# A change to a kernel

A Trainium2 kernel in raw Bass. Each change is traced through the code before it is run; then its result is given, and at the end why.

## The inputs

From the reference program:

~~~python
kernel_name = 'mk_conv_preact_d1_conv_nhwc128_r4_3df941'
_drawn_inputs = setup_inputs
def setup_inputs(seed: int=0):
    np.random.seed(seed)
    _w = jnp.asarray
    def _rec_inputs():
        import jax
        import jax.numpy as jnp
        _gk = jax.random.key(seed)
        x = -0.0003957 + 1 * jax.random.normal(jax.random.fold_in(_gk, 1), (32, 56, 56, 32), jnp.float32)
        return x
    x = _rec_inputs()
    def _L0_conv_setup():
        import jax, jax.numpy as jnp
        import numpy as np
        M_FILTERS = 5
        key = jax.random.key(seed)
        ks = jax.random.split(key, 5)
        X = jax.random.normal(ks[0], (32, 56, 56, 32), dtype=jnp.float32)
        W = jax.random.normal(ks[1], (3, 3, 32, 32), dtype=jnp.float32) * 0.1
        beta = jax.random.normal(ks[2], (3,), dtype=jnp.float32)
        v = jax.random.normal(ks[3], (3,), dtype=jnp.float32) * 0.1
        bias = jax.random.normal(ks[4], (3,), dtype=jnp.float32) * 0.1
        return {'X': X, 'W': W, 'beta': beta, 'v': v, 'bias': bias, 'stride': 1}
    _L0_conv_all = _L0_conv_setup()
    _L0_conv_in = {k: v for k, v in _L0_conv_all.items() if k in ('W', 'beta', 'v', 'bias')}
    del _L0_conv_all
    return {'x': x, 'L0_conv_W': _L0_conv_in['W'], 'L0_conv_beta': _L0_conv_in['beta'], 'L0_conv_v': _L0_conv_in['v'], 'L0_conv_bias': _L0_conv_in['bias']}
def setup_inputs(seed=0):
    import zlib
    import numpy as np
    out = dict(_drawn_inputs(seed))
    spreads = {}
    factors = {'L0_conv_bias': 34.0}
    for name, (base, spread) in spreads.items():
        noise = np.random.default_rng([zlib.crc32(name.encode()), seed]).standard_normal(out[name].shape)
        drawn = base * np.exp(spread * noise) if base else spread * noise
        out[name] = jnp.asarray(drawn.astype(out[name].dtype))
    for name, factor in factors.items():
        out[name] = (out[name] * factor).astype(out[name].dtype)
    return out
~~~

## The kernel

This version passes the check below. Parts that the changes do not touch are left out, as marked.

~~~python
from contextlib import ExitStack
import concourse.bass as bass
from concourse import mybir
FP32 = mybir.dt.float32
FP16 = mybir.dt.float16
ALU = mybir.AluOpType
ACT = mybir.ActivationFunctionType
AX = mybir.AxisListType
IMAGES, H, W, C = 32, 56, 56, 32
TAPS = 3
N_ACT = 3
M_FIL = 5
PAIRS = IMAGES // 2
ROWS = 2 * H
G = 4
BLOCKS = W // G
POS = BLOCKS * ROWS
HP = H + 2
BLK = 2 * HP
CHUNKS = 4
CB = [4, 4, 4, 2]
CO = [4, 4, 4, 3]
BANK = 512
UNROLL = 4
AHEAD = 3
GRID = 2.0 ** 9
LO_SCALE = 2.0 ** 10
# ... lines 28 to 33 stand in the diff
        def sb(name, shape, dt=FP32):
            return ctx.enter_context(nc.sbuf_tensor(name, shape, dt))
        def ps(name, shape):
            return ctx.enter_context(nc.psum_tensor(name, shape, FP32))
        def sem(name):
            return ctx.enter_context(nc.semaphore(name))
        x_nat = [sb(f"x_nat{i}", [ROWS, W * C]) for i in range(UNROLL)]
        y_nat = [sb(f"y_nat{i}", [ROWS, W * C]) for i in range(2)]
        x_ch = [sb(f"x_ch{i}", [128, 2, BLOCKS, H]) for i in range(2)]
        signs = [sb(f"signs{i}", [128, N_ACT, BLOCKS, 2, H], FP16) for i in range(2)]
        part1 = sb("part1", [128, POS], FP16)
        part2 = sb("part2", [128, POS], FP16)
        part3 = sb("part3", [128, POS], FP16)
        part4 = sb("part4", [128, POS], FP16)
        half_hi = sb("half_hi", [128, POS], FP16)
        s_even = [sb(f"s_even{i}", [128, 2, BLOCKS * BLK], FP16) for i in range(2)]
        s_odd = [sb(f"s_odd{i}", [128, 2, (BLOCKS + 1) * BLK], FP16) for i in range(2)]
        y_ch = [sb(f"y_ch{i}", [128, 4 * ROWS]) for i in range(2)]
        raw_stats = [sb(f"raw_stats{i}", [128, 2, 2, 6]) for i in range(2)]
        lane_stats = [sb(f"lane_stats{i}", [128, 2, 3]) for i in range(2)]
        spread_stats = [sb(f"spread_stats{i}", [128, G, 6]) for i in range(2)]
        moments = [sb(f"moments{i}", [128, 2, 2]) for i in range(2)]
        var_eps = sb("var_eps", [128, 2])
        root = sb("root", [128, 2])
        inv_root = sb("inv_root", [128, 2])
        twice_dev = sb("twice_dev", [128, 2])
        neg_thr = [sb(f"neg_thr{i}", [128, N_ACT, 2]) for i in range(2)]
        ident = sb("ident", [128, 128])
        own_group = sb("own_group", [128, G])
        same_ch = sb("same_ch", [128, G, C])
        same_ch_row = sb("same_ch_row", [128, C])
        wait_carrier = sb("wait_carrier", [128, 2, 2])
        opening = sb("opening", [128, 8])
        ones = sb("ones", [128, 128])
        eps_col = sb("eps_col", [128, 1])
        params = sb("params", [128, 3, N_ACT])
        magn = sb("magn", [128, N_ACT])
        pick = sb("pick", [128, 2, N_ACT])
        order = sb("order", [128, 2, N_ACT])
        tmp = sb("tmp", [128, 9, N_ACT])
# ... lines 74 to 89 stand in the diff
        y_const = sb("y_const", [128, 1])
        x_ps = [ps(f"x_ps{i}", [128, BANK]) for i in range(2)]
        conv_ps = [ps(f"conv_ps{i}", [128, BANK]) for i in range(2)]
        y_ps = [ps(f"y_ps{i}", [128, BANK]) for i in range(2)]
        stat_ps = ps("stat_ps", [128, BANK])
        w_ps = ps("w_ps", [128, BANK])
        x_loaded = [sem(f"x_loaded{i}") for i in range(UNROLL)]
        x_transposed = sem("x_transposed")
        x_copied = [sem(f"x_copied{i}") for i in range(2)]
        lanes_ready = sem("lanes_ready")
        gathered = sem("gathered")
        moments_ready = sem("moments_ready")
        root_ready = sem("root_ready")
        thr_ready = sem("thr_ready")
        signed = sem("signed")
        hi_made, lo_made = sem("hi_made"), sem("lo_made")
        shifted_hi = [sem(f"shifted_hi{i}") for i in range(2)]
        shifted_lo = [sem(f"shifted_lo{i}") for i in range(2)]
        conv_done = sem("conv_done")
        y_scaled = [sem(f"y_scaled{i}") for i in range(2)]
        y_transposed = sem("y_transposed")
        y_added = [sem(f"y_added{i}") for i in range(2)]
        y_stored = [sem(f"y_stored{i}") for i in range(2)]
        ident_zero, ident_ready = sem("ident_zero"), sem("ident_ready")
        same_ch_ready = sem("same_ch_ready")
# ... lines 115 to 120 stand in the diff
        w_summed = sem("w_summed")
        w_var_ready = sem("w_var_ready")
# ... lines 123 to 131 stand in the diff
        out_pairs = out.rearrange("(n a) h w c -> n (a h) (w c)", a=2)
        OPEN = 1
        def place(j, k, depth):
            return k % depth, (UNROLL // depth) * j + k // depth
        def stages(k0):
            return dict(load=k0 + UNROLL < PAIRS and k0 >= 0, bring=k0 + AHEAD < PAIRS,
                        stats=0 <= k0 + 2 < PAIRS, weigh=0 <= k0 + 1 < PAIRS, conv=k0 >= 0)
        HALF = C * 31
        LOOP = 3
        FULL = dict(load=True, bring=True, stats=True, weigh=True, conv=True)
        def main_steps(eng, step):
            with eng.Fori(0, LOOP) as j:
                for k in range(UNROLL):
# ... lines 145 to 154 stand in the diff
        block = ctx.enter_context(nc.Block())
        @block.sync
        def _(sp):
# ... lines 158 to 163 stand in the diff
                    for part, made, shifted in ((0, hi_made, shifted_hi), (1, lo_made, shifted_lo)):
                        sp.wait_ge(made, 4 * j + k + 2)
                        sp.dma_start(s_odd[b][0:64, part, BLK:], s_even[b][64:128, part, :])\
                            .then_inc(shifted[b], 16)
                        sp.dma_start(s_odd[b][64:128, part, 0:BLOCKS * BLK], s_even[b][0:64, part, :])\
                            .then_inc(shifted[b], 16)
                if conv:
                    b, uses = place(j, k, 2)
                    sp.wait_ge(y_added[1], OPEN + 2 * (4 * j + k) + 1)
                    sp.dma_start(out_pairs[4 * j + k][:, 0:HALF], y_nat[b][:, 0:HALF]).then_inc(y_stored[b], 16)
                    sp.wait_ge(y_added[1], OPEN + 2 * (4 * j + k + 1))
                    if load:
# ... lines 176 to 186 stand in the diff
                               pattern=[[-1, 128]], channel_multiplier=1).then_inc(ident_ready, 1)
# ... lines 188 to 195 stand in the diff
                    return
                r = 4 * j + k + 1
                b, _ = place(j, k + 1, 2)
                if conv:
# ... lines 200 to 206 stand in the diff
                    pool.tensor_scalar(part[:], signs[b][:, n].rearrange("p i a h -> p (i a h)"),
                                       ratio_lo[:, n - 1:n], 1.0, ALU.mult, ALU.mult).then_inc(lo_parts, 1)
                pool.wait_ge(lo_parts, 2 * (r + 1))
# ... lines 210 to 221 stand in the diff
                if c == 0 and not (isinstance(j, int) and 4 * j + q < 2):
                    act.wait_ge(signed, 6 * (4 * j + q - 1))
                act.wait_ge(x_transposed, CHUNKS * (4 * j + q) + c + 1)
                n = CB[c]
                act.activation(x_ch[b][:, :, 4 * c:4 * c + n, :].rearrange("p a i h -> p i a h"),
                               x_ps[c % 2][:, 0:n * ROWS].rearrange("p (i a h) -> p i a h", a=2, h=H),
                               ACT.Copy).then_inc(x_copied[c % 2], 1)
            def sign(j, k, n, a):
                b, _ = place(j, k, 2)
                act.activation(signs[b][:, n, :, a, :], x_ch[b][:, a], ACT.Sign,
                               bias=neg_thr[b][:, n, a:a + 1]).then_inc(signed, 1)
            def take_root(j, k):
                b, _ = place(j, k + 2, 2)
                act.wait_ge(moments_ready, 2 * (4 * j + k + 3))
                act.activation(root[:], moments[b][:, :, 1], ACT.Sqrt, bias=eps_col[:]).then_inc(root_ready, 1)
            def scale_out(j, k, c):
                b = c % 2
                act.wait_ge(conv_done, OPEN + CHUNKS * (4 * j + k) + c + 1)
                act.wait_ge(y_transposed, OPEN + CHUNKS * (4 * j + k) + c - 1 if c else
# ... lines 241 to 245 left out
                act.activation(y_ch[b][:, 0:n], conv_ps[b][:, 0:n], ACT.Copy,
                               scale=y_scale[:]).then_inc(y_scaled[b], 1)
            def step(j, k, load, bring, stats, weigh, conv):
# ... lines 249 to 261 left out
                if stats:
                    act.wait_ge(thr_ready, 3 * (4 * j + k + 3))
                    if not (isinstance(j, int) and 4 * j + k < 0):
                        act.wait_ge(hi_made, 4 * j + k + 1)
# ... lines 266 to 271 left out
                if stats:
                    sign(j, k + 2, 1, 1)
                if conv:
                    scale_out(j, k, 3)
                if bring:
                    copy_in(j, k, 2)
                    copy_in(j, k, 3)
                if stats:
# ... lines 280 to 292 stand in the diff
            done = {"n": 0, "base": 0}
# ... lines 294 to 324 stand in the diff
                link(tt(w_stat[:, 3:4], w_stat[:, 12:13], w_stat[:, 12:13], ALU.mult))
                tt(w_stat[:, 4:5], w_stat[:, 13:14], w_stat[:, 3:4], ALU.subtract).then_inc(w_var_ready, 1)
            def filter_bias():
                dve.wait_ge(w_root_ready, 1)
                dve.wait_ge(w_var_ready, 1)
                link(nc.vector.reciprocal(w_stat[:, 14:15], w_stat[:, 5:6]))
                link(tt(w_stat[:, 14:15], w_stat[:, 14:15], w_stat[:, 4:5], ALU.mult))
                link(tt(w_stat[:, 15:16], w_stat[:, 14:15], w_stat[:, 5:6], ALU.add))
                for m in range(M_FIL):
                    u = -1.0 + m * 2.0 / (M_FIL - 1)
                    stt(w_bias[:, m:m + 1], w_stat[:, 15:16], 0.5 * u, w_stat[:, 12:13],
                        ALU.mult, ALU.subtract).then_inc(w_bias_ready, 1)
# ... lines 337 to 354 left out
            def split_ratios():
                link(ts(tmp[:, 5, 0:1], order[:, 0, 0:1], 0.0, None, ALU.is_equal))
                link(tt(tmp[:, 5, 1:2], tmp[:, 5, 0:1], order[:, 0, 0:1], ALU.add))
                link(nc.vector.reciprocal(tmp[:, 5, 2:3], tmp[:, 5, 1:2]))
                link(ts(tmp[:, 6, 0:2], order[:, 0, 1:3], tmp[:, 5, 2:3], None, ALU.mult))
                link(ts(tmp[:, 7, 0:2], tmp[:, 6, 0:2], GRID, ROUND, ALU.mult, ALU.add))
                link(ts(ratio_hi[:], tmp[:, 7, 0:2], ROUND, 1.0 / GRID, ALU.subtract, ALU.mult))
# ... lines 362 to 416 stand in the diff
                return t.rearrange("p (r h) -> p r h", h=H)
            def add_x(j, k, c):
                b, _ = place(j, k, 2)
                s, _ = place(j, k, UNROLL)
                dve.wait_ge(y_transposed, OPEN + CHUNKS * (4 * j + k) + c + 1)
                lo, hi = max(16 * c - 1, 0), min(16 * c + 15, W)
                off = C if c == 0 else 0
                stt(y_nat[b][:, C * lo:C * hi], y_ps[c % 2][0:ROWS, off:off + C * (hi - lo)],
                    y_const[0:ROWS, :], x_nat[s][:, C * lo:C * hi],
                    ALU.add, ALU.add).then_inc(y_added[c % 2], 1)
            def lane_moments(j, k, half):
                b, _ = place(j, k, 2)
                for i in range(2):
                    dve.wait_ge(x_copied[i], 2 * (4 * j + k) + half + 1)
# ... lines 431 to 509 stand in the diff
                for k in range(UNROLL):
                    step(j, k, **FULL)
                assert done["n"] - start == UNROLL * MARKS_PER_STEP, (done["n"] - start) / UNROLL
            done["base"], done["n"] = 0, start + UNROLL * MARKS_PER_STEP * LOOP
            for k in range(UNROLL):
                step(LOOP, k, **stages(UNROLL * LOOP + k))
        @block.tensor
        def _(pe):
            def bring_in(j, k, c):
                q = k + AHEAD
                s, uses = place(j, q, UNROLL)
                if c == 0:
                    pe.wait_ge(x_loaded[s], 16 * (uses + 1))
                if not (isinstance(j, int) and 4 * j + q == 0 and c < 2):
                    pe.wait_ge(x_copied[c % 2], 2 * (4 * j + q) + c // 2)
                for i in range(CB[c]):
                    blk = 4 * c + i
                    last = nc.tensor.transpose(x_ps[c % 2][:, i * ROWS:(i + 1) * ROWS],
                                               x_nat[s][:, 128 * blk:128 * (blk + 1)], ident[0:ROWS, 0:ROWS])
                last.then_inc(x_transposed, 1)
            def gather_lanes(j, k):
                q = 4 * j + k + 2
                b, _ = place(j, k + 2, 2)
                pe.wait_ge(lanes_ready, q + 1)
                if not (isinstance(j, int) and q == 0):
                    pe.wait_ge(moments_ready, 2 * q)
                nc.tensor.matmul(stat_ps[:, 0:6 * G], same_ch[:].rearrange("p g c -> p (g c)"),
                                 spread_stats[b][:].rearrange("p g s -> p (g s)"),
                                 start=True, stop=True).then_inc(gathered, 1)
            PRODUCTS = [(0, 0), (0, 1), (1, 2)]
            def convolve(j, k, c, stats=False):
                b, uses = place(j, k, 2)
                bank = c % 2
                pe.wait_ge(y_scaled[bank], OPEN + 2 * (4 * j + k) + c // 2)
                even = s_even[b][:].rearrange("p s (r h) -> p s r h", h=HP)
                odd = s_odd[b][:].rearrange("p s (r h) -> p s r h", h=HP)
                for n, (part, kind) in enumerate(PRODUCTS):
# ... lines 547 to 552 left out
                    for t in range(TAPS):
# ... lines 554 to 558 left out
                        last = nc.tensor.matmul(conv_ps[bank][64:128, 0:CB[c] * ROWS], wt,
                                                even[:, part, r0:r0 + 2 * CB[c], t:t + H], start=first, stop=end)
                last.then_inc(conv_done, 1)
            def bring_out(j, k, c):
                bank = c % 2
                pe.wait_ge(y_scaled[bank], OPEN + 2 * (4 * j + k) + c // 2 + 1)
                pe.wait_ge(y_added[bank], OPEN + 2 * (4 * j + k) + c // 2)
                for i in range(CO[c]):
                    p = 128 if i < CB[c] else C
                    last = nc.tensor.transpose(y_ps[bank][0:ROWS, 128 * i:128 * i + p],
                                               y_ch[bank][0:p, i * ROWS:(i + 1) * ROWS], ident[0:p, 0:p])
                last.then_inc(y_transposed, 1)
            def step(j, k, load, bring, stats, weigh, conv):
# ... lines 572 to 579 stand in the diff
                    bring_out(j, k, 0)
                    convolve(j, k, 2)
                if bring:
                    bring_in(j, k, 1)
                if conv:
                    bring_out(j, k, 1)
                    convolve(j, k, 3)
                if bring:
                    bring_in(j, k, 2)
                if conv:
                    bring_out(j, k, 2)
                if bring:
                    bring_in(j, k, 3)
                if conv:
                    bring_out(j, k, 3)
            pe.wait_ge(w_lane_stats, 1)
            pe.wait_ge(consts_ready, 1)
# ... lines 597 to 610 stand in the diff
def kernel(**inputs):
    import numpy as np
    import concourse.bacc as bacc
    from concourse.bass_utils import run_bass_kernel_spmd
# ... lines 615 to 624 left out
~~~

## The check

Each version is built for the chip and then run in the instruction-level simulator with its race detector on. The run must end, and the outputs must be finite and agree with the reference within bounds. A version can fail by a data race, a semaphore race, a deadlock, NaN or inf, wrong values, a read of memory that it has not written, or a refusal by the build. The simulator fills memory that was never written with NaN and refuses most reads of bytes that still belong to an earlier tile. The race detector takes semaphore waits and drains, with what follows from them, as order. Queue order serves between TensorE's matmuls and transposes, except in the row-tile case below; on another engine it does not order a compute instruction's write after an earlier compute instruction's read, whatever the distance. It also counts as data races, when nothing orders them, two engines on one PSUM bank and 32-partition quadrant, reads included; two matmuls from different row tiles of one tiling mode into one bank and quadrant; and two Pool instructions in which different Q7 cores both read or both write the same 16 partitions, the cores being counted from each operand's start partition. A wait on an engine's compute instruction covers its earlier compute instructions. Most reads of SBUF or PSUM bytes last written under another tensor's name are refused, padding included.

## Change 1, to the kernel above

~~~diff
--- before.py
+++ after.py
@@ -28,6 +28,8 @@
 W_SCALE = 2.0 ** 10
 ROUND = 1.5 * 2.0 ** 23
 GN_EPS = 1e-5
+GC = C // 2
+GP = GC * (M_FIL + 1)
 def preact_conv_kernel(nc, x, w, beta, v, bias, out):
     ctx = ExitStack()
     with ctx:
@@ -74,16 +76,20 @@
         ratio_hi = sb("ratio_hi", [128, 2])
         ratio_lo = sb("ratio_lo", [128, 2])
         w_raw = sb("w_raw", [128, TAPS, 2, C])
-        filt = sb("filt", [128, M_FIL + 1, TAPS, 2, C])
-        prod = sb("prod", [96, M_FIL + 1, TAPS, C])
+        filt = sb("filt", [128, TAPS, 2, C, M_FIL + 1])
+        gram_prod = sb("gram_prod", [GP, M_FIL + 1, GC])
         w_stat = sb("w_stat", [128, 16])
         w_bias = sb("w_bias", [128, M_FIL])
-        gram_lane = sb("gram_lane", [96, M_FIL, M_FIL + 1])
+        gram_lane = sb("gram_lane", [GP, M_FIL + 1])
+        gram_spread = sb("gram_spread", [GP, M_FIL, M_FIL + 1])
+        own_filter = sb("own_filter", [GP, M_FIL])
+        same_col = sb("same_col", [GP, GC])
         gram = sb("gram", [128, M_FIL, M_FIL + 1])
         outer = sb("outer", [128, M_FIL, M_FIL + 1])
         neg_row = sb("neg_row", [128, M_FIL, M_FIL + 1])
         alpha = sb("alpha", [128, M_FIL])
-        inv = sb("inv", [128, 4])
+        inv = sb("inv", [128, M_FIL])
+        size = sb("size", [128, 3])
         w_eff = sb("w_eff", [128, TAPS, 2, C])
         w_mm = sb("w_mm", [128, 3, TAPS, 2, C], FP16)
         y_scale = sb("y_scale", [128, 1])
@@ -115,6 +121,7 @@
         pads_ready = sem("pads_ready")
         ratios_ready = sem("ratios_ready")
         params_loaded = sem("params_loaded")
+        bias_loaded = sem("bias_loaded")
         w_loaded = sem("w_loaded")
         consts_ready = sem("consts_ready")
         w_lane_stats = sem("w_lane_stats")
@@ -123,9 +130,13 @@
         w_root_ready = sem("w_root_ready")
         w_bias_ready = sem("w_bias_ready")
         w_signed = sem("w_signed")
+        w_copied = sem("w_copied")
+        corners_zero = sem("corners_zero")
+        gram_made = sem("gram_made")
         gram_lanes = sem("gram_lanes")
         gram_summed = sem("gram_summed")
         w_ready = sem("w_ready")
+        out_terms_ready = sem("out_terms_ready")
         vec = sem("vec")
         lo_parts = sem("lo_parts")
         x_pairs = x.rearrange("(n a) h w c -> n (a h) (w c)", a=2)
@@ -145,10 +156,6 @@
                     step(j, k, **FULL)
             for k in range(UNROLL):
                 step(LOOP, k, **stages(UNROLL * LOOP + k))
-        def program(eng, step):
-            for k in range(-AHEAD, 0):
-                step(0, k, **stages(k))
-            main_steps(eng, step)
         def load_filter(eng, o):
             eng.dma_start(w_raw[C * o:C * (o + TAPS), :, o, :], w.rearrange("a k i o -> (k i) a o"))\
                 .then_inc(w_loaded, 16)
@@ -158,6 +165,7 @@
             load_filter(sp, 0)
             for k in range(UNROLL):
                 sp.dma_start(x_nat[k][:], x_pairs[k]).then_inc(x_loaded[k], 16)
+            sp.dma_start(params[:, 2, :], bias.partition_broadcast(128)).then_inc(bias_loaded, 16)
             def step(j, k, load, bring, stats, weigh, conv):
                 if weigh:
                     b, uses = place(j, k + 1, 2)
@@ -176,11 +184,14 @@
                         s, _ = place(j, k, UNROLL)
                         sp.dma_start(x_nat[s][:], x_pairs[4 * j + k + UNROLL]).then_inc(x_loaded[s], 16)
                     sp.dma_start(out_pairs[4 * j + k][:, HALF:], y_nat[b][:, HALF:]).then_inc(y_stored[b], 16)
-            program(sp, step)
+            step(0, -1, **stages(-1))
+            main_steps(sp, step)
             for b in range(2):
                 sp.wait_ge(y_stored[b], 16 * (OPEN + PAIRS))
         @block.gpsimd
         def _(pool):
+            for i, p in enumerate((beta, v)):
+                pool.dma_start(params[:, i, :], p.partition_broadcast(128)).then_inc(params_loaded, 16)
             pool.memset(ident[:], 0.0).then_inc(ident_zero, 1)
             pool.wait_ge(ident_zero, 1)
             pool.affine_select(out=ident[:], in_=ident[:], compare_op=ALU.not_equal, fill=1.0, base=0,
@@ -188,8 +199,19 @@
             for i, (s, n) in enumerate([(conv_done, 1), (y_transposed, 1), (y_scaled[0], 1), (y_scaled[1], 1),
                                         (y_added[0], 1), (y_added[1], 1), (y_stored[0], 16), (y_stored[1], 16)]):
                 pool.memset(opening[:, i:i + 1], 0.0).then_inc(s, n)
-            for t in (s_odd[0], s_odd[1], s_even[0], s_even[1]):
-                pool.memset(t[:], 0.0).then_inc(pads_ready, 1)
+            for b in range(2):
+                edge = s_even[b][:].rearrange("p s (r h) -> p (s r) h", h=HP)
+                pool.memset(edge[:, :, 0], 0.0).then_inc(pads_ready, 1)
+                pool.memset(edge[:, :, HP - 1], 0.0).then_inc(pads_ready, 1)
+                pool.memset(s_odd[b][:, :, 0:BLK], 0.0).then_inc(pads_ready, 1)
+                pool.memset(s_odd[b][:, :, BLOCKS * BLK:], 0.0).then_inc(pads_ready, 1)
+            pool.wait_ge(w_loaded, 32)
+            pool.tensor_copy(filt[0:96, :, 0, :, M_FIL], w_raw[0:96, :, 0, :]).then_inc(w_copied, 1)
+            pool.wait_ge(w_copied, 1)
+            pool.wait_ge(w_signed, M_FIL)
+            pool.memset(filt[0:C, :, 1, :, 0:M_FIL], 0.0).then_inc(corners_zero, 1)
+            pool.memset(filt[3 * C:4 * C, :, 0, :, 0:M_FIL], 0.0).then_inc(corners_zero, 1)
+            pool.wait_ge(corners_zero, 2)
             pool.wait_ge(ratios_ready, 1)
             def step(j, k, load, bring, stats, weigh, conv):
                 if not weigh:
@@ -200,7 +222,7 @@
                     pool.wait_ge(lo_made, r)
                     pool.wait_ge(conv_done, OPEN + CHUNKS * (r - 1))
                 else:
-                    pool.wait_ge(pads_ready, 4)
+                    pool.wait_ge(pads_ready, 8)
                 for n, part in ((1, part3), (2, part4)):
                     pool.wait_ge(signed, 6 * r + 2 * n)
                     pool.tensor_tensor(wait_carrier[:, n - 1, :], ratio_lo[:], ratio_lo[:], ALU.add)
@@ -210,12 +232,11 @@
                 pool.tensor_tensor(s_even[b][:, 1, :].rearrange("p (r h) -> p r h", h=HP)[:, :, 1:1 + H],
                                    part3[:].rearrange("p (r h) -> p r h", h=H),
                                    part4[:].rearrange("p (r h) -> p r h", h=H), ALU.add).then_inc(lo_made, 1)
-            program(pool, step)
+            step(0, -1, **stages(-1))
+            main_steps(pool, step)
         @block.scalar
         def _(act):
             load_filter(act, 1)
-            for i, p in enumerate((beta, v, bias)):
-                act.dma_start(params[:, i, :], p.partition_broadcast(128)).then_inc(params_loaded, 16)
             def copy_in(j, k, c):
                 q = k + AHEAD
                 b, _ = place(j, q, 2)
@@ -280,13 +301,27 @@
                     sign(j, k + 2, 2, 0)
             act.wait_ge(w_var_ready, 1)
             act.activation(w_stat[:, 5:6], w_stat[:, 4:5], ACT.Sqrt).then_inc(w_root_ready, 1)
-            step(0, -3, **stages(-3))
+            for c in range(CHUNKS):
+                copy_in(0, -3, c)
             act.wait_ge(w_bias_ready, M_FIL)
             for m in range(M_FIL):
-                act.activation(filt[:, m], w_raw[:], ACT.Sign, bias=w_bias[:, m:m + 1]).then_inc(w_signed, 1)
+                act.activation(filt[:, :, :, :, m], w_raw[:], ACT.Sign, bias=w_bias[:, m:m + 1]).then_inc(w_signed, 1)
+            copy_in(0, -2, 0)
+            copy_in(0, -2, 1)
             act.wait_ge(consts_ready, 1)
-            for k in (-2, -1):
-                step(0, k, **stages(k))
+            take_root(0, -2)
+            copy_in(0, -2, 2)
+            copy_in(0, -2, 3)
+            act.wait_ge(thr_ready, 3)
+            for n, a in ((1, 0), (1, 1), (2, 0), (2, 1), (0, 0), (0, 1)):
+                sign(0, 0, n, a)
+            take_root(0, -1)
+            for c in range(CHUNKS):
+                copy_in(0, -1, c)
+            act.wait_ge(thr_ready, 6)
+            for n, a in ((1, 0), (1, 1), (2, 0)):
+                sign(0, 1, n, a)
+            act.wait_ge(out_terms_ready, 1)
             main_steps(act, step)
         @block.vector
         def _(dve):
@@ -294,31 +329,37 @@
             def mark(ins):
                 ins.then_inc(vec, 1)
                 done["n"] += 1
-            def settle():
-                dve.wait_ge(vec, done["base"] + done["n"])
+            def count():
+                return done["n"]
+            def settle(n=None):
+                dve.wait_ge(vec, done["base"] + (done["n"] if n is None else n))
             def link(ins):
                 mark(ins)
                 settle()
             tt, ts, stt = nc.vector.tensor_tensor, nc.vector.tensor_scalar, nc.vector.scalar_tensor_tensor
             nc.vector.memset(w_raw[0:C, :, 1, :], 0.0)
             nc.vector.memset(w_raw[3 * C:4 * C, :, 0, :], 0.0)
-            mark(nc.vector.memset(gram_lane[:], 0.0))
             for i in range(2):
                 mark(nc.vector.memset(lane_stats[i][:], 1.0))
             nc.vector.memset(ones[:], 1.0)
             nc.vector.memset(eps_col[:], GN_EPS).then_inc(consts_ready, 1)
-            dve.wait_ge(ident_ready, 1)
-            mark(nc.vector.reduce_sum(own_group[:], ident[:].rearrange("p (g c) -> p g c", g=G), axis=AX.X))
-            link(nc.vector.reduce_sum(same_ch_row[:], ident[:].rearrange("p (g c) -> p c g", g=G), axis=AX.X))
-            nc.vector.tensor_copy(same_ch[:], same_ch_row[:].unsqueeze(1).broadcast_to([128, G, C]))\
-                .then_inc(same_ch_ready, 1)
+            def masks():
+                dve.wait_ge(ident_ready, 1)
+                mark(nc.vector.reduce_sum(own_group[:], ident[:].rearrange("p (g c) -> p g c", g=G), axis=AX.X))
+                mark(nc.vector.reduce_sum(same_ch_row[:], ident[:].rearrange("p (g c) -> p c g", g=G), axis=AX.X))
+                n = count()
+                col = ident[0:GP, 0:GP].rearrange("p (c m) -> p m c", c=GC)
+                mark(nc.vector.reduce_sum(own_filter[:], col[:, 0:M_FIL], axis=AX.X))
+                mark(nc.vector.reduce_sum(same_col[:], col.rearrange("p m c -> p c m"), axis=AX.X))
+                settle(n)
+                nc.vector.tensor_copy(same_ch[:], same_ch_row[:].unsqueeze(1).broadcast_to([128, G, C]))\
+                    .then_inc(same_ch_ready, 1)
             def filter_lanes():
                 dve.wait_ge(w_loaded, 32)
                 link(nc.vector.bn_stats(w_stat[0:96, 6:12], w_raw[0:96, :, 0, :]))
                 link(nc.vector.bn_aggr(w_stat[0:96, 0:2], w_stat[0:96, 6:12]))
                 link(tt(w_stat[0:96, 2:3], w_stat[0:96, 0:1], w_stat[0:96, 0:1], ALU.mult))
                 tt(w_stat[0:96, 1:2], w_stat[0:96, 1:2], w_stat[0:96, 2:3], ALU.add).then_inc(w_lane_stats, 1)
-                mark(nc.vector.tensor_copy(filt[:, M_FIL], w_raw[:]))
             def filter_var():
                 dve.wait_ge(w_summed, 1)
                 link(ts(w_stat[:, 12:14], w_ps[:, 0:2], 1.0 / 96, None, ALU.mult))
@@ -362,55 +403,57 @@
                 link(tt(tmp[:, 3, 0:2], tmp[:, 6, 0:2], ratio_hi[:], ALU.subtract))
                 ts(ratio_lo[:], tmp[:, 3, 0:2], LO_SCALE, None, ALU.mult).then_inc(ratios_ready, 1)
             def filter_gram():
-                dve.wait_ge(w_signed, M_FIL)
-                for m in range(M_FIL):
-                    n = M_FIL + 1 - m
-                    me = filt[0:96, m, :, 0, :]
-                    link(tt(prod[:, m:], filt[0:96, m:, :, 0, :], me.unsqueeze(1).broadcast_to([96, n, TAPS, C]),
-                            ALU.mult))
-                    last = nc.vector.reduce_sum(gram_lane[:, m, m:], prod[:, m:].rearrange("p m a c -> p m (a c)"),
-                                                axis=AX.X)
-                    if m < M_FIL - 1:
-                        link(last)
-                last.then_inc(gram_lanes, 1)
-            def filter_solve():
-                dve.wait_ge(gram_summed, 1)
-                link(nc.vector.tensor_copy(gram[:], w_ps[:, 0:30].rearrange("p (m n) -> p m n", m=M_FIL)))
-                for m in range(M_FIL):
-                    link(nc.vector.reciprocal(inv[:, 0:1], gram[:, m, m:m + 1]))
-                    link(ts(neg_row[:, m, m:], gram[:, m, m:], inv[:, 0:1], -1.0, ALU.mult, ALU.mult))
-                    r = M_FIL - 1 - m
-                    if r:
-                        col = gram[:, m, m + 1:M_FIL].unsqueeze(2).broadcast_to([128, r, r + 1])
-                        row = neg_row[:, m, m + 1:].unsqueeze(1).broadcast_to([128, r, r + 1])
-                        link(tt(outer[:, m + 1:, m + 1:], col, row, ALU.mult))
-                        link(tt(gram[:, m + 1:, m + 1:], gram[:, m + 1:, m + 1:], outer[:, m + 1:, m + 1:], ALU.add))
-                link(ts(alpha[:], neg_row[:, :, M_FIL], -1.0, None, ALU.mult))
+                dve.wait_ge(gram_made, 1)
+                link(tt(gram_prod[:], w_ps[0:GP, 0:GP].rearrange("p (c m) -> p m c", c=GC),
+                        same_col[:].unsqueeze(1).broadcast_to([GP, M_FIL + 1, GC]), ALU.mult))
+                link(nc.vector.reduce_sum(gram_lane[:], gram_prod[:], axis=AX.X))
+                tt(gram_spread[:], own_filter[:].unsqueeze(2).broadcast_to([GP, M_FIL, M_FIL + 1]),
+                   gram_lane[:].unsqueeze(1).broadcast_to([GP, M_FIL, M_FIL + 1]), ALU.mult).then_inc(gram_lanes, 1)
+            def eliminate(m):
+                g = gram[:]
+                r = M_FIL - 1 - m
+                mark(nc.vector.reciprocal(inv[:, m:m + 1], g[:, m, m:m + 1]))
+                if r:
+                    link(tt(outer[:, m + 1:, m + 1:], g[:, m, m + 1:M_FIL].unsqueeze(2).broadcast_to([128, r, r + 1]),
+                            g[:, m, m + 1:].unsqueeze(1).broadcast_to([128, r, r + 1]), ALU.mult))
+                    mark(stt(gram[:, m + 1:, m + 1:], outer[:, m + 1:, m + 1:], inv[:, m:m + 1],
+                             g[:, m + 1:, m + 1:], ALU.mult, ALU.subtract))
+                    n = count()
+                    mark(ts(neg_row[:, m, m + 1:], g[:, m, m + 1:], inv[:, m:m + 1], -1.0, ALU.mult, ALU.mult))
+                else:
+                    n = count()
+                    settle()
+                mark(ts(alpha[:, m:m + 1], g[:, m, M_FIL:], inv[:, m:m + 1], None, ALU.mult))
+                settle(n)
+            def substitute():
+                settle()
                 for m in range(M_FIL - 1, 0, -1):
                     link(stt(alpha[:, 0:m], neg_row[:, 0:m, m], alpha[:, m:m + 1], alpha[:, 0:m], ALU.mult, ALU.add))
             def filter_parts():
                 flat_w = w_eff[:].rearrange("p a o c -> p (a o c)")
-                fl = [filt[:, m].rearrange("p a o c -> p (a o c)") for m in range(M_FIL)]
+                fl = [filt[:, :, :, :, m].rearrange("p a o c -> p (a o c)") for m in range(M_FIL)]
+                dve.wait_ge(corners_zero, 2)
                 mark(stt(w_stat[:, 6:11], alpha[:], -1.0, alpha[:], ALU.mult, ALU.max))
                 link(ts(flat_w, fl[0], alpha[:, 0:1], None, ALU.mult))
-                mark(nc.vector.reduce_sum(inv[:, 1:2], w_stat[:, 6:11], axis=AX.X))
-                for m in range(1, M_FIL):
-                    link(stt(flat_w, fl[m], alpha[:, m:m + 1], flat_w, ALU.mult, ALU.add))
-                    if m == 1:
-                        mark(nc.vector.reciprocal(inv[:, 2:3], inv[:, 1:2]))
-                link(ts(flat_w, flat_w, inv[:, 2:3], W_SCALE, ALU.mult, ALU.mult))
+                mark(nc.vector.reduce_sum(size[:, 0:1], w_stat[:, 6:11], axis=AX.X))
+                link(stt(flat_w, fl[1], alpha[:, 1:2], flat_w, ALU.mult, ALU.add))
+                mark(nc.vector.reciprocal(size[:, 1:2], size[:, 0:1]))
+                link(stt(flat_w, fl[2], alpha[:, 2:3], flat_w, ALU.mult, ALU.add))
+                mark(ts(size[:, 2:3], size[:, 1:2], W_SCALE, None, ALU.mult))
+                link(stt(flat_w, fl[3], alpha[:, 3:4], flat_w, ALU.mult, ALU.add))
+                mark(ts(y_scale[:], size[:, 0:1], order[:, 0, 0:1], 1.0 / W_SCALE, ALU.mult, ALU.mult))
+                link(stt(flat_w, fl[4], alpha[:, 4:5], flat_w, ALU.mult, ALU.add))
                 wm = [w_mm[:, i].rearrange("p a o c -> p (a o c)") for i in range(3)]
-                link(nc.vector.tensor_copy(wm[0], flat_w))
-                mark(tt(wm[1], flat_w, wm[0], ALU.subtract))
-                link(ts(wm[2], wm[0], 1.0 / LO_SCALE, None, ALU.mult))
-                mark(nc.vector.memset(w_mm[0:C, :, :, 1, :], 0.0))
-                mark(nc.vector.memset(w_mm[3 * C:4 * C, :, :, 0, :], 0.0))
-                mark(ts(y_scale[:], inv[:, 1:2], order[:, 0, 0:1], 1.0 / W_SCALE, ALU.mult, ALU.mult))
+                link(ts(wm[0], flat_w, size[:, 2:3], None, ALU.mult))
+                stt(wm[1], flat_w, size[:, 2:3], wm[0], ALU.mult, ALU.subtract).then_inc(w_ready, 1)
+                ts(wm[2], wm[0], 1.0 / LO_SCALE, None, ALU.mult).then_inc(w_ready, 1)
+            def out_const():
                 mark(nc.vector.reduce_sum(w_stat[:, 0:1], alpha[:], axis=AX.X))
+                dve.wait_ge(bias_loaded, 16)
                 link(tt(tmp[:, 0, :], params[:, 0, :], params[:, 2, :], ALU.mult))
                 link(nc.vector.reduce_sum(w_stat[:, 1:2], tmp[:, 0, :], axis=AX.X))
-                tt(y_const[:], w_stat[:, 0:1], w_stat[:, 1:2], ALU.mult).then_inc(w_ready, 1)
-                dve.wait_ge(w_ready, 1)
+                tt(y_const[:], w_stat[:, 0:1], w_stat[:, 1:2], ALU.mult).then_inc(out_terms_ready, 1)
+                dve.wait_ge(out_terms_ready, 1)
             def flat(b, n):
                 return signs[b][:, n].rearrange("p i a h -> p (i a h)")
             def rows(t):
@@ -431,79 +474,112 @@
                 for a in range(2):
                     mark(nc.vector.bn_stats(raw_stats[b][:, a, half, :],
                                             x_ch[b][:, a, 7 * half:7 * half + 7, :].rearrange("p i h -> p (i h)")))
+            def spread_lanes(j, k):
+                b, _ = place(j, k, 2)
+                for a in range(2):
+                    mark(nc.vector.bn_aggr(lane_stats[b][:, a, 1:3],
+                                           raw_stats[b][:, a].rearrange("p i s -> p (i s)")))
+                settle()
+                tt(spread_stats[b][:], own_group[:].unsqueeze(2).broadcast_to([128, G, 6]),
+                   lane_stats[b][:].rearrange("p a s -> p (a s)").unsqueeze(1).broadcast_to([128, G, 6]),
+                   ALU.mult).then_inc(lanes_ready, 1)
+            def pair_moments(j, k):
+                q = 4 * j + k
+                b, _ = place(j, k, 2)
+                st = stat_ps[:, 0:G * 6].rearrange("p (g a s) -> p g a s", g=G, a=2)
+                for a in range(2):
+                    nc.vector.bn_aggr(moments[b][:, a, :], st[:, :, a, :]).then_inc(moments_ready, 1)
+                dve.wait_ge(moments_ready, 2 * (q + 1))
+                mark(ts(var_eps[:], moments[b][:, :, 1], GN_EPS, None, ALU.add))
+            def thresholds(j, k):
+                q = 4 * j + k
+                b, _ = place(j, k, 2)
+                dve.wait_ge(root_ready, q + 1)
+                link(nc.vector.reciprocal(inv_root[:], root[:]))
+                link(tt(twice_dev[:], var_eps[:], inv_root[:], ALU.mult))
+                link(tt(twice_dev[:], twice_dev[:], root[:], ALU.add))
+                for n in range(N_ACT):
+                    stt(neg_thr[b][:, n, :], twice_dev[:], order[:, 1, n:n + 1], moments[b][:, :, 0],
+                        ALU.mult, ALU.subtract).then_inc(thr_ready, 1)
+            def weigh_sign(j, k, n, part):
+                b, _ = place(j, k, 2)
+                dve.wait_ge(signed, 6 * (4 * j + k) + 2 * n)
+                mark(ts(part[:], flat(b, n), ratio_hi[:, n - 1:n], None, ALU.mult))
+            def sum_high(j, k, before=True):
+                r = 4 * j + k
+                b, _ = place(j, k, 2)
+                dve.wait_ge(signed, 6 * (r + 1))
+                if before:
+                    dve.wait_ge(conv_done, OPEN + CHUNKS * (r - 1))
+                else:
+                    dve.wait_ge(pads_ready, 8)
+                tt(s_even[b][:, 0, :].rearrange("p (r h) -> p r h", h=HP)[:, :, 1:1 + H], rows(half_hi[:]),
+                   signs[b][:, 0].rearrange("p i a h -> p (i a) h"), ALU.add).then_inc(hi_made, 1)
             def step(j, k, load, bring, stats, weigh, conv):
-                p = 4 * j + k
-                q, r = p + 2, p + 1
-                qb, rb = (k + 2) % 2, (k + 1) % 2
                 if stats:
                     lane_moments(j, k + 2, 1)
                     settle()
                 if weigh:
-                    dve.wait_ge(signed, 6 * r + 2)
-                    mark(ts(part1[:], flat(rb, 1), ratio_hi[:, 0:1], None, ALU.mult))
-                if stats:
-                    for a in range(2):
-                        mark(nc.vector.bn_aggr(lane_stats[qb][:, a, 1:3],
-                                               raw_stats[qb][:, a].rearrange("p i s -> p (i s)")))
-                    settle()
-                    tt(spread_stats[qb][:], own_group[:].unsqueeze(2).broadcast_to([128, G, 6]),
-                       lane_stats[qb][:].rearrange("p a s -> p (a s)").unsqueeze(1).broadcast_to([128, G, 6]),
-                       ALU.mult).then_inc(lanes_ready, 1)
+                    weigh_sign(j, k + 1, 1, part1)
+                if stats:
+                    spread_lanes(j, k + 2)
                 if weigh:
-                    dve.wait_ge(signed, 6 * r + 4)
-                if stats:
-                    dve.wait_ge(gathered, q + 1)
+                    dve.wait_ge(signed, 6 * (4 * j + k + 1) + 4)
+                if stats:
+                    dve.wait_ge(gathered, 4 * j + k + 3)
                 if weigh:
-                    mark(ts(part2[:], flat(rb, 2), ratio_hi[:, 1:2], None, ALU.mult))
-                if stats:
-                    st = stat_ps[:, 0:G * 6].rearrange("p (g a s) -> p g a s", g=G, a=2)
-                    for a in range(2):
-                        nc.vector.bn_aggr(moments[qb][:, a, :], st[:, :, a, :]).then_inc(moments_ready, 1)
-                    dve.wait_ge(moments_ready, 2 * (q + 1))
-                    mark(ts(var_eps[:], moments[qb][:, :, 1], GN_EPS, None, ALU.add))
+                    weigh_sign(j, k + 1, 2, part2)
+                if stats:
+                    pair_moments(j, k + 2)
                 if weigh:
                     settle()
-                    mark(tt(half_hi[:], part1[:], part2[:], ALU.add))
-                    settle()
-                    dve.wait_ge(signed, 6 * (r + 1))
-                    if conv:
-                        dve.wait_ge(conv_done, OPEN + CHUNKS * (r - 1))
-                    else:
-                        dve.wait_ge(pads_ready, 4)
-                    tt(s_even[rb][:, 0, :].rearrange("p (r h) -> p r h", h=HP)[:, :, 1:1 + H], rows(half_hi[:]),
-                       signs[rb][:, 0].rearrange("p i a h -> p (i a) h"), ALU.add).then_inc(hi_made, 1)
-                if stats:
-                    dve.wait_ge(root_ready, q + 1)
-                    mark(nc.vector.reciprocal(inv_root[:], root[:]))
-                    settle()
-                    mark(tt(twice_dev[:], var_eps[:], inv_root[:], ALU.mult))
-                    settle()
-                    mark(tt(twice_dev[:], twice_dev[:], root[:], ALU.add))
-                    settle()
-                    for n in range(N_ACT):
-                        stt(neg_thr[qb][:, n, :], twice_dev[:], order[:, 1, n:n + 1], moments[qb][:, :, 0],
-                            ALU.mult, ALU.subtract).then_inc(thr_ready, 1)
-                if conv:
-                    dve.wait_ge(y_stored[k % 2], 16 * (OPEN + 4 * j + 2 * (k // 2)))
-                    add_x(j, k, 0)
-                    add_x(j, k, 1)
+                    link(tt(half_hi[:], part1[:], part2[:], ALU.add))
+                    sum_high(j, k + 1)
+                if stats:
+                    thresholds(j, k + 2)
+                dve.wait_ge(y_stored[k % 2], 16 * (OPEN + 4 * j + 2 * (k // 2)))
+                add_x(j, k, 0)
+                add_x(j, k, 1)
                 if bring:
                     lane_moments(j, k + AHEAD, 0)
-                if conv:
-                    add_x(j, k, 2)
-                    add_x(j, k, 3)
+                add_x(j, k, 2)
+                add_x(j, k, 3)
             filter_lanes()
-            dve.wait_ge(params_loaded, 48)
+            masks()
+            filter_var()
+            filter_bias()
+            dve.wait_ge(params_loaded, 32)
             order_beta()
-            filter_var()
+            lane_moments(0, 0, 0)
+            lane_moments(0, 0, 1)
+            settle()
+            spread_lanes(0, 0)
             split_ratios()
-            filter_bias()
-            step(0, -3, **stages(-3))
-            step(0, -2, **stages(-2))
+            dve.wait_ge(gathered, 1)
+            pair_moments(0, 0)
+            thresholds(0, 0)
             filter_gram()
-            step(0, -1, **stages(-1))
-            filter_solve()
+            lane_moments(0, 1, 0)
+            dve.wait_ge(gram_summed, 1)
+            link(nc.vector.tensor_copy(gram[:], w_ps[:, 128:128 + 30].rearrange("p (m n) -> p m n", m=M_FIL)))
+            eliminate(0)
+            eliminate(1)
+            lane_moments(0, 1, 1)
+            eliminate(2)
+            weigh_sign(0, 0, 1, part1)
+            spread_lanes(0, 1)
+            eliminate(3)
+            eliminate(4)
+            substitute()
+            weigh_sign(0, 0, 2, part2)
+            dve.wait_ge(gathered, 2)
+            pair_moments(0, 1)
+            link(tt(half_hi[:], part1[:], part2[:], ALU.add))
+            sum_high(0, 0, before=False)
+            thresholds(0, 1)
             filter_parts()
+            out_const()
+            lane_moments(0, 2, 0)
             start = done["n"]
             with dve.Fori(0, LOOP) as j:
                 done["base"] = UNROLL * MARKS_PER_STEP * j
@@ -572,8 +648,6 @@
                 if conv:
                     convolve(j, k, 0)
                     convolve(j, k, 1, stats)
-                elif stats:
-                    gather_lanes(j, k)
                 if bring:
                     bring_in(j, k, 0)
                 if conv:
@@ -597,14 +671,32 @@
             nc.tensor.matmul(w_ps[:, 0:2], ones[0:96, :], w_stat[0:96, 0:2], start=True, stop=True)\
                 .then_inc(w_summed, 1)
             pe.wait_ge(ident_ready, 1)
-            step(0, -3, **stages(-3))
+            for c in range(CHUNKS):
+                bring_in(0, -3, c)
+            bring_in(0, -2, 0)
+            bring_in(0, -2, 1)
             pe.wait_ge(same_ch_ready, 1)
-            step(0, -2, **stages(-2))
+            gather_lanes(0, -2)
+            pe.wait_ge(w_signed, M_FIL)
+            pe.wait_ge(w_copied, 1)
+            for a in range(TAPS):
+                for h in range(C // GC):
+                    col = slice(GC * h, GC * (h + 1))
+                    fc = filt[0:96, a, 0, col, :].rearrange("p c m -> p (c m)")
+                    last = nc.tensor.matmul(w_ps[0:GP, 0:GP], fc, fc, start=a + h == 0,
+                                            stop=(a + 1) * (h + 1) == TAPS * (C // GC))
+            last.then_inc(gram_made, 1)
+            bring_in(0, -2, 2)
+            bring_in(0, -2, 3)
             pe.wait_ge(gram_lanes, 1)
-            nc.tensor.matmul(w_ps[:, 0:30], ones[0:96, :], gram_lane[:].rearrange("p m n -> p (m n)"),
+            nc.tensor.matmul(w_ps[:, 128:128 + 30], ones[0:GP, :], gram_spread[:].rearrange("p m n -> p (m n)"),
                              start=True, stop=True).then_inc(gram_summed, 1)
-            step(0, -1, **stages(-1))
-            pe.wait_ge(w_ready, 1)
+            bring_in(0, -1, 0)
+            bring_in(0, -1, 1)
+            gather_lanes(0, -1)
+            bring_in(0, -1, 2)
+            bring_in(0, -1, 3)
+            pe.wait_ge(w_ready, 2)
             main_steps(pe, step)
 MARKS_PER_STEP = 13
 _INS = ["x", "L0_conv_W", "L0_conv_beta", "L0_conv_v", "L0_conv_bias"]
~~~

### Trace

1. Hunks in order.
 - Constants: GC=16, GP=96.
 - Buffers: `filt` becomes [128,3,2,32,6]; `prod` becomes `gram_prod` [96,6,16]; `gram_lane` [96,6]; new `gram_spread`, `own_filter`, `same_col`, `size`; `inv` [128,5].
 - Semaphores: `bias_loaded`, `w_copied`, `corners_zero`, `gram_made`, `out_terms_ready`.
 - `program` goes; SP and Pool run only `step(0, -1)`; SP loads bias, Pool loads beta and v.
 - Pool: edge memsets (`pads_ready` to 8), a copy into `filt`, corner memsets.
 - ACT: an explicit prologue.
 - DVE: masks, a PE-based gram, a new elimination, merged scaling, helper functions, an explicit prologue.
 - PE: an explicit prologue, six gram matmuls into `w_ps[0:96,0:96]`, the sum into columns 128 to 157, and `w_ready` 2.

2. Parameter loads. Pool's two DMAs raise `params_loaded` to 32 and DVE waits 32. Bias is read by `tt(tmp[:, 0, :], params[:, 0, :], params[:, 2, :]...)` after `bias_loaded` 16. The body of `order_beta` is left out; `order` has two rows, which suits beta and v. No printed line reads bias early.

3. Pads: does every byte of `s_even` and `s_odd` still get written? A part of `s_even` is 14*116 = 1624 = 28 rows of 58. Columns 0 and 57 of all 56 (s r) rows are zeroed; DVE's and Pool's sums fill 1 to 56. `s_odd` columns 0:116 and 1624:1740 are zeroed; DMA fills 116:1740 on partitions 0:64 and 0:1624 on 64:128. Everything is covered. The DMAs overwrite some zeroed bytes, but SP waits `hi_made`, which follows DVE's `pads_ready` 8. There are four memsets for each of two buffers, so 8 is reached. Pair 1 needs no new wait, since DVE and Pool have already passed 8.

4. `filt` writers. ACT writes slots m=0..4 on all partitions; Pool copies slot 5 on 0:96, o=0, after `w_loaded` 32. The byte sets are disjoint, though interleaved. Corner memsets wait `w_signed` 5, so they follow ACT. ACT reads `w_raw` corners that DVE zeroed; `w_bias_ready` is a later DVE increment and covers them. Slot 5 outside that copy stays unwritten: are those bytes read? The gram reads `filt[0:96, a, 0, col, :]`, all written, with PE waiting `w_signed` and `w_copied`. `filter_parts` reads m<5 only. The corners lie at o=1 on 0:32 and o=0 on 96:128, outside the gram. Pool cores: the copy and first memset start at 0, so core k holds the same partitions; the memset of 96:128 starts at 96, but Pool waits `w_copied` 1 before it, which covers its earlier full-width memsets, and `corners_zero` 2 after it.

5. Gram algebra. Column (c m) of the product gives [96,96] summed over 3 taps and 2 halves. `start` holds at a=h=0; `(a+1)*(h+1)==6` only at a=2,h=1. `gram_prod` keeps c'=c through `same_col`, the reduction gives `gram_lane[p,m']`, `own_filter` places it in row m, and `ones[0:96]` sums the partitions. Views: `ident` 96 columns as (16 6), with own_filter from `col[:, 0:5]`. Each DVE instruction has one PSUM input at most.

6. `w_ps` bank. PE's first matmul is read by `filter_var`; the gram waits `w_signed`, behind `w_bias_ready`, behind that read. The sum matmul waits `gram_lanes`, issued after `gram_prod` read the bank and was settled. DVE reads 128:158 after `gram_summed`. No engine pair overlaps in the bank.

7. Elimination by hand. m=0: inv0 is marked, then the `outer` link settles both. `stt` gives outer*inv - g, which is the Schur complement negated. At m=1 everything is negated, so `neg_row` = -g*inv and `alpha` = g5*inv keep their values, and outer*inv - g flips the sign back. Does `settle(n)` wait for the right instruction? n is taken after `stt`, so the next reciprocal and the next `outer` write follow it. At m=4 n is taken after the reciprocal, `settle()` waits for it, and alpha[4] is covered by `settle()` at the head of `substitute`. Column-oriented back substitution links each step. This solves the same system.

8. `filter_parts`. `size0` is read after the fl[1] link, `size1` after fl[2], `size2` after fl[3] and fl[4]. Zero corners in `filt` make the `w_mm` corners zero, replacing the removed memsets; `corners_zero` 2 is awaited. `y_scale` is settled before `wm[0]`, and ACT sees it through `out_terms_ready`. The two `w_ready` increments match PE's wait.

9. A suspicious spot: `half_hi` in the DVE prologue is issued with no `settle()` after `weigh_sign(0, 0, 2, part2)`. The Trainium skill's Vector page warns that a same-engine read after write can be stale. Between them, `pair_moments(0, 1)` does `dve.wait_ge(moments_ready, 2 * (q + 1))` = 4 on `bn_aggr` instructions issued after `part2`. A wait on an engine's compute instruction covers its earlier compute instructions, so part1 and part2 have landed. The `link` then settles `half_hi` for `sum_high`.

10. Other prologue hazards. `raw_stats[1]` is settled by links in `eliminate(2)` before `spread_lanes(0, 1)`. `var_eps` is settled by the first link in `thresholds`. ACT rewrites `root` for pair 1 after `thr_ready` 3, past DVE's reads. `sign(0,0)` reads `x_ch[0]`, ACT's own write, behind `thr_ready` 3, which follows DVE's `x_copied` waits. `copy_in(0,-1,0)` waits `signed` 6, reached. `stat_ps` is rewritten for pair 1 after `moments_ready` 2.

11. Deadlock walk.
 - PE: `w_summed`, bring_in pair 0, pair 1 chunks 0 and 1 (`x_copied` 2 each), then the gather needs `lanes_ready` 1.
 - DVE reaches `spread_lanes(0, 0)` after `w_root_ready` and two copies per bank, both from ACT before any later wait.
 - ACT signs the weights after `w_bias_ready`, copies pair 1 chunks 0 and 1, then needs `moments_ready` 2, which DVE gives after `gathered` 1.
 - PE's gram needs Pool's copy, which waits on loads only. ACT's pair 1 chunks 2 and 3 follow the gram; DVE needs them at `lane_moments(0, 1, 1)`.
 - `gathered` 2 needs bring_in pair 2 chunks 0 and 1 (`x_copied` 4), then `lanes_ready` 2, given before DVE waits.
 - ACT's `take_root(0, -1)` needs `moments_ready` 4, then copies pair 2; PE's chunk 2 waits `x_copied[0]` 5, given.
 - DVE's `corners_zero` needs Pool, which waits only `w_signed`. `out_terms_ready` comes before `lane_moments(0, 2, 0)`. No cycle appears.

12. Steady loop. Marks: 2+1+2+1+1+1+3+2 = 13, equal to `MARKS_PER_STEP`. `add_x` loses its `if conv`, but every remaining step has k>=0. In the last trips `weigh` and `stats` go false as before. ACT's prologue leaves three signs of pair 1; the step lines that finish them (249 to 261) are left out, while `sign(j, k + 2, 2, 0)` as a step's printed last sign fits that split. The removed `elif stats: gather_lanes` is replaced by explicit calls, and later gathers ride in `convolve(..., stats)`.

13. Weighing. No fault was found on any printed path. The riskiest new access is the `half_hi` read of `part2`, closed by the `moments_ready` wait in `pair_moments`; next are the interleaved `filt` writers, disjoint by bytes. The left-out `order_beta` and ACT step lines keep some doubt. The forecast is a pass.

Verdict before the run: it passes the check (chance of passing: 82 in 100).

### Result

The version passed the check.

## Why change 1 passed

A near version failed with a data race:

~~~text
RaceCondition: Single-core race (core 0)
READ(w_raw) without proper synchronization with prior op WRITE(w_raw) which is DVE instruction #1, but this READ is only synchronized with DVE instructions through #0.
Prior Instruction I-814 : DVE Memset out=[dt.float32@w_raw_set+32:[[192, 32], [64, 3], [1, 32]]] mode=Const constant=0 
Current Instruction I-267 :  PL TensorCopy wait:S[w_loaded]>=32 out=[dt.float32@filt_set+5:[[1152, 128], [6, 192]]] in=[dt.float32@w_raw_set:[[192, 128], [1, 192]]]  update:S[w_copied]++1
~~~

From that version to this one:

~~~diff
--- before.py
+++ after.py
@@ -207,8 +207,10 @@
                 pool.memset(s_odd[b][:, :, BLOCKS * BLK:], 0.0).then_inc(pads_ready, 1)
             pool.wait_ge(w_loaded, 32)
-            pool.tensor_copy(filt[:, :, :, :, M_FIL], w_raw[:]).then_inc(w_copied, 1)
+            pool.tensor_copy(filt[0:96, :, 0, :, M_FIL], w_raw[0:96, :, 0, :]).then_inc(w_copied, 1)
+            pool.wait_ge(w_copied, 1)
             pool.wait_ge(w_signed, M_FIL)
             pool.memset(filt[0:C, :, 1, :, 0:M_FIL], 0.0).then_inc(corners_zero, 1)
             pool.memset(filt[3 * C:4 * C, :, 0, :, 0:M_FIL], 0.0).then_inc(corners_zero, 1)
+            pool.wait_ge(corners_zero, 2)
             pool.wait_ge(ratios_ready, 1)
             def step(j, k, load, bring, stats, weigh, conv):
~~~

The easiest place to break is Pool's early read of `w_raw`. Four writers fill that buffer: the two `load_filter` DMAs, counted by `w_loaded`, and DVE's memsets of `w_raw[0:C, :, 1, :]` and `w_raw[3 * C:4 * C, :, 0, :]`, which carry no increment. Of these writers, Pool waits only for the two DMAs, through `w_loaded`, before the copy; its earlier wait on `ident_zero` is on its own memset.

The near version copied `w_raw[:]`. Its message names exactly this: Pool's TensorCopy I-267, under `wait:S[w_loaded]>=32`, reads what DVE Memset I-814 wrote at `w_raw_set+32` over 32 partitions, the o=1 corner. Pool was synchronized with DVE only "through #0", and the memset is #1.

This version copies `filt[0:96, :, 0, :, M_FIL]` from `w_raw[0:96, :, 0, :]`. Those are the bytes of `load_filter(sp, 0)` alone, clear of both memsets, so `w_loaded` covers the read. ACT still reads the zeroed corners, but after `w_bias_ready`, which later DVE instructions raise.

The deciding rule, from the statement of the check and the message, is that a read must be ordered, by waits or drains and what follows from them, after each writer of its bytes; here the completion of the `load_filter` DMAs says nothing about DVE's memsets. The two waits added with the narrowing are not tested singly: not run.

On a chip. No chip run of this version is shown, and a pass in the simulator leaves that open.

The trace in hindsight. The forecast was right. Step 4 decided it by recording that Pool copies "on 0:96, o=0, after `w_loaded` 32"; it set DVE's corner memsets against ACT's read but never against Pool's, the near version's fault. Step 13 instead ranked the `part2` read riskiest; its closure by `moments_ready` 4 recounts correctly.

Step 11 is false twice. "Pool's copy, which waits on loads only": Pool waits `ident_zero` first. "Pool, which waits only `w_signed`": before the corner memsets Pool also waits `ident_zero`, `w_loaded` 32 and `w_copied` 1. All can be met without DVE's later work, so no cycle follows.

Steps 2 and 12 rested on left-out lines, `order_beta` and ACT's step; the pass settles those doubts for the simulator.

To carry over. When a copy moves to another engine and starts on a DMA semaphore, list every writer of the bytes it reads, memsets included, and either narrow the read to the DMA's bytes or wait on the other writers too.
